# A change to a kernel

A Trainium2 kernel in raw Bass. Each change is traced through the code before it is run; then its result is given, and at the end why.

## The inputs

From the reference program:

~~~python
kernel_name = 'mk_conv_attn_hybrid_d4_conv_nhwc128_c0e06e'
~~~

The reference program's inputs, by name, type and shape:

~~~text
x: float32 [4, 64, 64, 128]
L0_conv_w_qkv: float32 [128, 384]
L0_conv_b_qkv: float32 [384]
L0_conv_w_dw: float32 [384, 1, 3, 3]
L0_conv_b_dw: float32 [384]
L0_conv_pconv_off_w: float32 [4, 32, 32, 3, 3]
L0_conv_w_off: float32 [4, 18, 128]
L0_conv_b_off: float32 [4, 18]
L0_conv_pconv_mask_w: float32 [32, 32, 3, 3]
L0_conv_w_mask: float32 [9, 128]
L0_conv_b_mask: float32 [9]
L0_conv_w_proj: float32 [128, 128]
L0_conv_b_proj: float32 [128]
L1_conv_w_qkv: float32 [128, 384]
L1_conv_w_out: float32 [128, 128]
L1_conv_b_out: float32 [128]
L1_conv_ln_scale: float32 [128]
L2_attn_Wq: float32 [128, 128]
L2_attn_bq: float32 [128]
L2_attn_Wk: float32 [128, 128]
L2_attn_bk: float32 [128]
L2_attn_Wv: float32 [128, 128]
L2_attn_bv: float32 [128]
L2_ffn_gate_w: float32 [64, 128]
L2_ffn_gate_b: float32 [64]
L2_ffn_weight1: float32 [64, 129, 512]
L2_ffn_weight2: float32 [64, 513, 128]
L3_attn_W: float32 [384, 128]
L3_attn_b: float32 [384]
L3_ffn_sigma: float32 [16]
L3_ffn_phi: float32 [4096, 16]
L3_ffn_M_u: float32 [4, 3, 128, 128]
L3_ffn_M_phi_plus: float32 [4, 16, 128, 128]
L3_ffn_M_phi_minus: float32 [4, 16, 128, 128]
L3_ffn_log_weights: float32 [4]
L3_ffn_gumbel: float32 [4]
~~~

## The kernel

This version passes the check below. Parts that the changes do not touch are left out, as marked.

~~~python
from contextlib import ExitStack
import numpy as np
import concourse.bass as bass
from concourse import mybir
F32 = mybir.dt.float32
F32R = mybir.dt.float32r
U32 = mybir.dt.uint32
I32 = mybir.dt.int32
ALU = mybir.AluOpType
ACT = mybir.ActivationFunctionType
AX = mybir.AxisListType.X
P = 128
BATCH, H, W, C = 4, 64, 64, 128
N = H * W
NT = N // P
# ... lines 16 to 21 left out
NG = N // 512
# ... lines 23 to 27 left out
CH = 64
DELTA = 2 * CH - 1
FREQ = 64
def bcast(row, n):
    return row.unsqueeze(0).broadcast_to([n, row.shape[0]])
class Stage:
# ... lines 34 to 42 left out
    def gates(self):
        if Stage.passed is None or Stage.passed[0] is not self.nc:
            Stage.passed = (self.nc, self.nc.alloc_semaphore("passed"))
        return [Stage.passed[1]] * 5
    def sb(self, name, shape, dt=F32):
        return self.ctx.enter_context(self.nc.sbuf_tensor(f"{self.name}_{name}", shape, dt))
    def psum(self, name, shape):
        return self.ctx.enter_context(self.nc.psum_tensor(f"{self.name}_{name}", shape, F32))
    def sem(self, name):
        self.sems.append(self.nc.alloc_semaphore(f"{self.name}_{name}"))
        return self.sems[-1]
class Chain:
    def __init__(self, eng, sem, gate, base=0):
        self.eng, self.sem, self.gate, self.base, self.n = eng, sem, gate, base, 0
# ... lines 57 to 60 left out
def hold(eng, sem, value, gate):
    eng.wait_ge(sem, value)
    if not isinstance(value, int):
        eng.sem_inc(gate, 1)
# ... lines 65 to 84 left out
def project_and_sample_points(nc, x, w_qkv, b_qkv, w_dw, b_dw, pconv_off, pconv_mask, w_off, b_off, w_mask, b_mask,
                              ident, gmean, cy, cx, ctile, base, records, meta):
    with ExitStack() as ctx:
        st = Stage(nc, ctx, "l0a")
        tok = st.sb("tok", [P, NT, C])
# ... lines 90 to 100 left out
        base_s = st.sb("base", [P, GT])
        id_s = st.sb("id", [P, P])
# ... lines 103 to 118 left out
        ps = [st.psum(f"ps{i}", [P, 512]) for i in range(6)]
        ps_s = st.psum("pss", [P, 8])
        s_const = st.sem("const")
        s_zero = st.sem("zero")
        s_border = st.sem("border")
        s_x = st.sem("x")
        s_job = st.sem("job")
# ... lines 126 to 143 left out
        s_gate = st.gates()
# ... lines 145 to 162 left out
        def after(kind, f=None):
# ... lines 164 to 167 left out
        block = ctx.enter_context(nc.Block())
        @block.sync
        def _(sp):
# ... lines 171 to 198 left out
            def load(b):
                tiles = x[one(b), :, :].rearrange("o (t p) c -> (o p) t c", p=P)
# ... lines 201 to 225 left out
        def _(pool):
            pool.memset(pad_k[:, :, :], 0.0).then_inc(s_zero, 1)
            pool.memset(pad_q[:, :, :], 0.0).then_inc(s_zero, 1)
            pool.memset(wa_s[:, :], 0.0).then_inc(s_zero, 1)
            pool.memset(wb_s[:, :], 0.0).then_inc(s_zero, 1)
            pool.memset(wc_s[:, :], 0.0).then_inc(s_zero, 1)
            pool.memset(kv_c[:, :, :], 0.0).then_inc(s_zero, 1)
            pool.wait_ge(s_zero, 6)
            with pool.Fori(0, BATCH) as b:
                hold(pool, s_offs, b * NG + 1, s_gate[1])
                pool.memset(pad_q[:, 0, :], 0.0).then_inc(s_border, 1)
                pool.memset(pad_q[:, PH - 1, :], 0.0).then_inc(s_border, 1)
                pool.memset(pad_q[:, 1:1 + H, 0], 0.0).then_inc(s_border, 1)
                pool.memset(pad_q[:, 1:1 + H, PH - 1], 0.0).then_inc(s_border, 1)
                hold(pool, s_dw, b * 3 + 2, s_gate[1])
                pool.memset(pad_q[2 * HC:3 * HC, 1:1 + H, W - 1], 0.0).then_inc(s_edge, 1)
        @block.tensor
        def _(pe):
            pe.wait_ge(s_const, CONSTS)
            with pe.Fori(0, BATCH) as b:
                hold(pe, s_x, b * 32 + 32, s_gate[2])
                hold(pe, s_offs, b * NG + 1, s_gate[2])
                for n, (kind, at, out) in enumerate(jobs):
# ... lines 249 to 257 left out
                    if kind == "qkv":
                        f, g = at
                        if n == NG:
# ... lines 261 to 263 left out
                            for i in range(3):
                                mm = pe.matmul(ps_s[:, 2 + i:3 + i], wq_s[:, i * P:i * P + P], sc[:, 3:4], start=True, stop=True)
# ... lines 266 to 341 left out
        def _(dve):
# ... lines 343 to 346 left out
            with dve.Fori(0, BATCH) as b:
# ... lines 348 to 381 left out
                for g in range(NG):
                    n = NJ - NG + g
                    hold(dve, s_job, b * NJ + n + 1, s_gate[4])
                    dve.tensor_tensor(off[:, 4 * g:4 * g + 4, :], ps[n % NB][:, :].rearrange("p (t k) -> p t k", k=P)[:, :, 0:OFFS],
                                      bo_s[:, :].unsqueeze(1).broadcast_to([P, 4, OFFS]), ALU.add).then_inc(s_offs, 1)
# ... lines 387 to 418 left out
def sample_and_attend(nc, x, records, meta, w_proj, b_proj, ident, out):
    AHEAD = 4
    with ExitStack() as ctx:
        st = Stage(nc, ctx, "l0b")
        row = [st.sb(f"row{i}", [P, META]) for i in range(AHEAD)]
        res = [st.sb(f"res{i}", [P, C]) for i in range(AHEAD)]
# ... lines 425 to 433 left out
        id_s = st.sb("id", [P, P])
# ... lines 435 to 441 left out
        s_const = st.sem("const")
# ... lines 443 to 452 left out
        s_gate = st.gates()
        STEPS, SCORED, SUMMED = 13, 6, 12
        TILES = BATCH * NT
        block = ctx.enter_context(nc.Block())
        @block.sync
        def _(sp):
            sp.dma_start(id_s[:, :], ident).then_inc(s_const, 16)
            sp.dma_start(wp_s[:, :], w_proj).then_inc(s_const, 16)
            sp.dma_start(bp_s[:, :], b_proj).then_inc(s_const, 16)
            for t in range(TILES):
                s = t % AHEAD
                if t >= AHEAD:
                    sp.wait_ge(s_dve, (t - AHEAD + 1) * STEPS)
                sp.dma_start(row[s][:, :], meta[t, :, :]).then_inc(s_row[s], 16)
                sp.dma_start(res[s][:, :], x[t, :, :]).then_inc(s_row[s], 16)
        @block.gpsimd
        def _(pool):
            def tile(i, s):
                hold(pool, s_row[s], 32 * i + 32, s_gate[1])
                for k in range(GT):
                    pool.indirect_dma_start(out=rec[s % 2][:, k, :], out_offset=None, in_=records,
                                            in_offset=bass.IndirectOffsetOnAxis(ap=row[s][:, k:k + 1].bitcast(U32), axis=0)
                                            ).then_inc(s_rec[s % 2], 16)
            for s in range(AHEAD):
                if s >= 2:
                    pool.wait_ge(s_dve, (s - 2) * STEPS + SUMMED)
                tile(0, s)
            with pool.Fori(1, TILES // AHEAD) as i:
                for s in range(AHEAD):
                    hold(pool, s_dve, (AHEAD * i + s - 2) * STEPS + SUMMED, s_gate[1])
                    tile(i, s)
# ... lines 484 to 522 left out
        def _(act):
            for t in range(TILES):
                s, two = t % AHEAD, t % 2
                act.wait_ge(s_row[s], 32 * (t // AHEAD + 1))
                act.activation(ps_q[two][:, :], row[s][:, QUERY:META], ACT.Copy).then_inc(s_query, 1)
                act.wait_ge(s_dve, t * STEPS + SCORED)
                act.activation(prob[:, :], score[:, :], ACT.Exp).then_inc(s_exp, 1)
                act.wait_ge(s_att, t + 1)
                act.activation(att_c[:, :], ps_a[:, :], ACT.Copy).then_inc(s_attc, 1)
                act.wait_ge(s_dve, (t + 1) * STEPS)
                act.dma_start(out[t, :, :], fin[two][:, :]).then_inc(s_fin[two], 16)
            for s in range(2):
                act.wait_ge(s_fin[s], 16 * (TILES // 2))
        @block.tensor
        def _(pe):
            pe.wait_ge(s_const, 48)
            pe.wait_ge(s_ones, 1)
            for t in range(TILES):
                pe.wait_ge(s_dve, t * STEPS + SUMMED)
                pe.transpose(ps_a[:, :], att_t[:, :], id_s[:, :]).then_inc(s_att, 1)
                pe.wait_ge(s_attc, t + 1)
                pe.matmul(ps_p[:, :], att_c[:, :], wp_s[:, :], start=True, stop=False)
                pe.matmul(ps_p[:, :], ones[:, :], bp_s[:, :], start=False, stop=True).then_inc(s_proj, 1)
def linear_attention_layer(nc, x, w_qkv, w_out, b_out, ln_scale, ident, gmean, out):
    with ExitStack() as ctx:
        st = Stage(nc, ctx, "l1")
        tok = st.sb("tok", [P, NT, C])
# ... lines 550 to 554 left out
        id_s = st.sb("id", [P, P])
# ... lines 556 to 579 left out
        ps = [st.psum(f"ps{i}", [P, 512]) for i in range(6)]
        ps_s = st.psum("pss", [P, 512])
        ps_c = st.psum("psc", [P, 512])
        s_const = st.sem("const")
        s_zero = st.sem("zero")
        s_x = st.sem("x")
        s_job = st.sem("job")
# ... lines 587 to 606 left out
        s_out = st.sem("out")
        s_dve = st.sem("dve")
        s_gate = st.gates()
# ... lines 610 to 614 left out
        block = ctx.enter_context(nc.Block())
        @block.sync
        def _(sp):
# ... lines 618 to 620 left out
            sp.sem_inc(s_out, 1)
            def tiles(dram, b):
                at = slice(b, b + 1) if isinstance(b, int) else bass.ds(b, 1)
                return dram[at, :, :].rearrange("o (t p) c -> (o p) t c", p=P)
            def load(b):
                for h in range(0, P, P // 2):
                    sp.dma_start(tok[h:h + P // 2, :, :], tiles(x, b)[h:h + P // 2, :, :]).then_inc(s_x, 16)
            def store(b):
                for h in range(0, P, P // 2):
                    sp.dma_start(tiles(out, b)[h:h + P // 2, :, :], fin[h:h + P // 2, :, :]).then_inc(s_out, 16)
# ... lines 631 to 637 left out
            sp.wait_ge(s_out, BATCH * 32 + 1)
        @block.tensor
        def _(pe):
            pe.wait_ge(s_const, 6 * 16)
            pe.wait_ge(s_zero, 2)
            with pe.Fori(0, BATCH) as b:
                hold(pe, s_x, b * 32 + 32, s_gate[1])
                hold(pe, s_act, b * NJ + 1, s_gate[1])
                for n, (kind, g) in enumerate(jobs):
# ... lines 647 to 674 left out
                    if kind == "qt":
                        if g == 0:
                            hold(pe, s_act, b * NJ + FIRST["qt"] + 1, s_gate[1])
                            for t in range(NT):
                                mm = pe.matmul(ps_c[:, 0:P], qv[:, t, 1, :], k_t[:, t, :], start=t == 0, stop=t == NT - 1)
                            mm.then_inc(s_ctx, 1)
# ... lines 681 to 695 left out
                    last.then_inc(s_job, 1)
# ... lines 697 to 724 left out
        def _(dve):
            dve.memset(ones[:, :], 1.0).then_inc(s_zero, 1)
            dve.memset(blocks[:, :], 0.0).then_inc(s_zero, 1)
            dve.wait_ge(s_const, 6 * 16)
            dve.wait_ge(s_zero, 2)
            with dve.Fori(0, BATCH) as b:
# ... lines 731 to 763 left out
                step(dve.tensor_tensor(q, q, hm.unsqueeze(3).broadcast_to(per), ALU.subtract))
# ... lines 765 to 769 left out
                step(dve.tensor_tensor(q, q, hs.unsqueeze(3).broadcast_to(per), ALU.mult))
# ... lines 771 to 773 left out
                for h in range(4):
                    r = slice(HC * h, HC * h + HC)
                    ins = dve.tensor_copy(blocks[r, r], ps_c[r, r])
                step(ins)
                dve.sem_inc(s_blk, 1)
                hold(dve, s_mix, b + 1, gate)
                dve.tensor_scalar(mix[:, :], ps_c[:, P:2 * P], ksum[:, :], 1.0 / N, ALU.mult, ALU.mult).then_inc(s_mixc, 1)
                hold(dve, s_act, b * NJ + NJ + 1, gate)
                hold(dve, s_out, b * 32 + 1, gate)
                token_norm(dve, step, gate, k_t, fin, lst, lmv, lve[:, :], lrt[:, :], lsc[:, :], 1e-5, s_lvar, s_lstd, b + 1)
                step(dve.tensor_tensor(fin[:, :, :], fin[:, :, :], ls_s[:, :].unsqueeze(1).broadcast_to([P, NT, C]), ALU.mult))
                step(dve.tensor_tensor(fin[:, :, :], fin[:, :, :], tok[:, :, :], ALU.add))
                dve.sem_inc(s_fin, 1)
# ... lines 787 to 793 stand in the diff
        tok = st.sb("tok", [P, NT, C])
        unit = st.sb("unit", [P, 2, NT, C])
        chan = st.sb("chan", [P, N])
        k_c = st.sb("k_c", [P, N])
        logit = st.sb("logit", [P, N])
        rest = st.sb("rest", [P, N])
        id_s = st.sb("id", [P, P])
        wq_s = st.sb("wq", [P, C])
        wk_s = st.sb("wk", [P, C])
        wv_s = st.sb("wv", [P, C])
        b3_s = st.sb("b3", [P, 3])
        gw_s = st.sb("gw", [P, EXPERTS])
        gb_s = st.sb("gb", [P, 1])
        ones = st.sb("ones", [1, P])
        part = st.sb("part", [P, NG])
# ... lines 809 to 814 left out
        top = st.sb("top", [P, 8])
# ... lines 816 to 822 left out
        ps = [st.psum(f"ps{i}", [P, 512]) for i in range(6)]
        ps_s = st.psum("pss", [P, 512])
        s_const = st.sem("const")
        s_ones = st.sem("ones")
        s_x = st.sem("x")
        s_job = st.sem("job")
# ... lines 829 to 837 left out
        s_mid = st.sem("mid")
# ... lines 839 to 841 left out
        s_pick = st.sem("pick")
        s_pickout = st.sem("pickout")
        s_pool = st.sem("pool")
        s_pooled = st.sem("pooled")
        s_dve = st.sem("dve")
        s_gate = st.gates()
# ... lines 848 to 859 left out
        block = ctx.enter_context(nc.Block())
        def tiles(dram, b):
            return dram[bass.ds(b, 1), :, :].rearrange("o (t p) c -> (o p) t c", p=P)
        @block.sync
        def _(sp):
# ... lines 865 to 868 left out
            for h in range(2):
                sp.dma_start(gb_s[EXPERTS * h:EXPERTS * h + EXPERTS, :], gate_b).then_inc(s_const, 16)
            sp.sem_inc(s_midout, 1)
            sp.sem_inc(s_pickout, 1)
            with sp.Fori(0, BATCH // 2) as pair:
                for h in range(2):
                    hold(sp, s_free, pair * 2 + h + 1, s_gate[0])
                    hold(sp, s_midout, pair * 64 + 32 * h + 1, s_gate[0])
                    for r in (slice(0, P // 2), slice(P // 2, P)):
                        sp.dma_start(tok[r, :, :], tiles(x, pair * 2 + h)[r, :, :]).then_inc(s_x, 16)
                    hold(sp, s_mid, pair * 2 + h + 1, s_gate[0])
                    for r in (slice(0, P // 2), slice(P // 2, P)):
                        sp.dma_start(tiles(mid, pair * 2 + h)[r, :, :], tok[r, :, :]).then_inc(s_midout, 16)
                hold(sp, s_pick, pair + 1, s_gate[0])
                sp.dma_start(picks[:, bass.ds(pair, 1), :].rearrange("p o n -> p (o n)"), logit[:, :]).then_inc(s_pickout, 16)
# ... lines 884 to 887 left out
        def _(pe):
            pe.wait_ge(s_const, 10 * 16)
            pe.wait_ge(s_ones, 1)
            with pe.Fori(0, BATCH // 2) as pair:
                hold(pe, s_act, pair * NA + 1, s_gate[1])
                hold(pe, s_v, pair * ND + 1, s_gate[1])
                for n, (kind, h, g, _) in enumerate(jobs):
# ... lines 895 to 901 left out
                    if g == 0:
# ... lines 903 to 907 left out
                        if kind == "o":
                            hold(pe, s_diag, pair * 2 + h + 1, s_gate[1])
                            pe.matmul(ps_s[:, 0:P], wq_s[:, :], diag[:, :], start=True, stop=True)
                            pe.matmul(ps_s[0:1, P:2 * P], bkv[:, :], id_s[:, :], start=True, stop=True).then_inc(s_scaled, 1)
# ... lines 912 to 932 left out
                    last.then_inc(s_job, 1)
                hold(pe, s_act, pair * NA + NA + 1, s_gate[1])
                for h in range(2):
                    for t in range(NT):
                        mm = pe.matmul(ps_s[:, 256 + 64 * h:320 + 64 * h], unit[:, h, t, :], k_c[:, t * P + 64 * h:t * P + 64 * h + 64],
                                       start=t == 0, stop=t == NT - 1)
                    mm.then_inc(s_pool, 1)
# ... lines 940 to 971 left out
        def _(dve):
# ... lines 973 to 976 left out
            with dve.Fori(0, BATCH // 2) as pair:
                gate = s_gate[3]
                step = Chain(dve, s_dve, gate, pair * DVE_STEPS)
                for h in range(2):
# ... lines 981 to 996 left out
                    step(dve.tensor_scalar(diag[:, :], id_s[:, :], kv[:, :], None, ALU.mult))
# ... lines 998 to 1002 left out
                    for g in range(NG):
                        n = first + 3 * NG + g
                        hold(dve, s_job, pair * NJ + n + 1, gate)
                        t4 = tok[:, 4 * g:4 * g + 4, :].rearrange("p t c -> p (t c)")
                        step(dve.tensor_tensor(t4, t4, ps[n % NB][:, :], ALU.add))
                        dve.sem_inc(s_v, 1)
                    dve.sem_inc(s_mid, 1)
                    token_norm(dve, step, gate, tok, unit[:, h, :, :], lst, lmv, lve[:, :], lrt[:, :], lsc[:, :], 1e-5,
# ... lines 1011 to 1020 left out
                step(dve.match_replace(rest[:, :], top[:, :], logit[:, :], 0.0))
                step(dve.reciprocal(total[:, :], total[:, :]))
                step(dve.tensor_tensor(logit[:, :], logit[:, :], rest[:, :], ALU.subtract))
                step(dve.tensor_scalar(logit[:, :], logit[:, :], total[:, :], None, ALU.mult))
                dve.sem_inc(s_pick, 1)
                for h in range(2):
                    hold(dve, s_pool, pair * 2 + 2, gate)
                    step(dve.tensor_copy(pooled[:, bass.ds(pair * 2 + h, 1), :].rearrange("p o e -> p (o e)"),
                                         ps_s[:, 256 + 64 * h:320 + 64 * h]))
                    dve.sem_inc(s_pooled, 1)
                assert step.n == DVE_STEPS, step.n
# ... lines 1032 to 1166 stand in the diff
        z = st.sb("z", [P, SIZES])
        gu = st.sb("gu", [P, SIZES])
        soft = st.sb("soft", [P, SIZES])
        hard = st.sb("hard", [P, SIZES])
        wgt = st.sb("wgt", [P, SIZES])
        none = st.sb("none", [P, 1])
        peak = st.sb("peak", [P, 1])
        total = st.sb("total", [P, 1])
        sg = st.sb("sg", [P, FILTERS])
        mp = st.sb("mp", [P, 2, SIZES, FILTERS, C])
        mu = st.sb("mu", [P, SIZES, LAGS, C])
        tin = st.sb("tin", [P, SIZES, NT])
        cin = st.sb("cin", [CH, SIZES])
        s_in = st.sem("in")
# ... lines 1181 to 1186 left out
        gate = st.gates()[0]
        block = ctx.enter_context(nc.Block())
        @block.sync
        def _(sp):
            for dst, src in ((z, bcast(log_weights, P)), (gu, bcast(gumbel, P)), (sg, bcast(sigma, P)), (cin, chunk_in)):
                sp.dma_start(dst[:, :], src).then_inc(s_in, 16)
            sp.dma_start(tin[:, :, :], tile_in).then_inc(s_in, 16)
            for i in range(SIZES):
                sp.dma_start(mu[:, i, :, :], m_u[i].rearrange("k d e -> d k e")).then_inc(s_mat, 16)
                for s, m in enumerate((m_plus, m_minus)):
                    sp.dma_start(mp[:, s, i, :, :], m[i].rearrange("k d e -> d k e")).then_inc(s_mat, 16)
            sp.wait_ge(s_end, 1)
        @block.scalar
        def _(act):
            act.wait_ge(s_z, 1)
            act.activation(soft[:, :], z[:, :], ACT.Exp, bias=peak[:, :], accum_out=total[:, :]).then_inc(s_exp, 1)
            for _ in range(2):
                act.activation(sg[:, :], sg[:, :], ACT.Sqrt).then_inc(s_root, 1)
                act.wait_ge(s_root, _ + 1)
        @block.vector
        def _(dve):
            step = Chain(dve, s_dve, gate)
            dve.wait_ge(s_in, 5 * 16)
# ... lines 1210 to 1240 left out
def causal_attention_layer(nc, x, w_t, b_qk, b_v, causal, ident, reverse, tile_mask, mats_u, resid, rev):
    V1 = C + 1
    with ExitStack() as ctx:
        st = Stage(nc, ctx, "l3a")
        tok = st.sb("tok", [P, NT, C])
# ... lines 1246 to 1255 left out
        id_s = st.sb("id", [P, P])
# ... lines 1257 to 1268 left out
        ps = [st.psum(f"ps{i}", [P, 512]) for i in range(8)]
        s_const = st.sem("const")
        s_zero = st.sem("zero")
        s_x = st.sem("x")
        s_job = st.sem("job")
# ... lines 1274 to 1282 left out
        s_res = st.sem("res")
        s_out = st.sem("out")
        s_revout = st.sem("revout")
        s_dve = st.sem("dve")
        s_gate = st.gates()
# ... lines 1288 to 1300 left out
        block = ctx.enter_context(nc.Block())
        def tiles(dram, b):
            at = slice(b, b + 1) if isinstance(b, int) else bass.ds(b, 1)
            return dram[at, :, :].rearrange("o (t p) c -> (o p) t c", p=P)
        HALVES = (slice(0, P // 2), slice(P // 2, P))
        @block.sync
        def _(sp):
# ... lines 1308 to 1311 left out
            def load(b):
                for r in HALVES:
                    sp.dma_start(tok[r, :, :], tiles(x, b)[r, :, :]).then_inc(s_x, 16)
            def store_resid(b):
                hold(sp, s_res, b + 1, s_gate[0])
                for r in HALVES:
                    sp.dma_start(tiles(resid, b)[r, :, :], tok[r, :, :]).then_inc(s_out, 16)
            def store_rev(b):
                hold(sp, s_act, b * NA + NA + 1, s_gate[0])
                for r in HALVES:
                    sp.dma_start(tiles(rev, b)[r, :, :], scr[r, :].rearrange("p (t c) -> p t c", c=C)).then_inc(s_revout, 16)
# ... lines 1323 to 1330 left out
            sp.wait_ge(s_out, BATCH * 32)
            sp.wait_ge(s_revout, BATCH * 32 + 1)
        @block.tensor
        def _(pe):
            pe.wait_ge(s_const, 6 * 16)
            pe.wait_ge(s_zero, 4)
            with pe.Fori(0, BATCH) as b:
                gate = s_gate[1]
                hold(pe, s_act, b * NA + 1, gate)
                for n, (kind, g, _) in enumerate(jobs):
# ... lines 1341 to 1396 left out
                    last.then_inc(s_job, 1)
# ... lines 1398 to 1434 left out
        def _(dve):
            dve.memset(ones[:, :], 1.0).then_inc(s_zero, 1)
            dve.memset(chan[:, 0:2], 0.0).then_inc(s_zero, 1)
            dve.memset(v_t[:, :, C], 1.0).then_inc(s_zero, 1)
            dve.memset(state[:, 0, :], 0.0).then_inc(s_zero, 1)
            dve.wait_ge(s_zero, 4)
            dve.wait_ge(s_const, 6 * 16)
            with dve.Fori(0, BATCH) as b:
# ... lines 1443 to 1475 left out
                part = ratio[:, 0:4, 0:C]
# ... lines 1477 to 1484 left out
                dve.sem_inc(s_res, 1)
                assert step.n == DVE_STEPS, step.n
def spectral_transforms(nc, rev, phi, dft_phi, dft_x, phi_hat, x_hat):
    with ExitStack() as ctx:
        st = Stage(nc, ctx, "l3t")
# ... lines 1490 to 1496 left out
        ps = [st.psum(f"ps{i}", [P, 512]) for i in range(8)]
        s_const = st.sem("const")
        s_in = [st.sem(f"in{i}") for i in range(2)]
        s_job = st.sem("job")
        s_act = st.sem("act")
        s_dve = st.sem("dve")
        s_out = st.sem("out")
        s_used = st.sem("used")
        s_store = [st.sem(f"store{i}") for i in range(2)]
        s_gate = st.gates()
        NX = CH * C // 512
        block = ctx.enter_context(nc.Block())
        @block.sync
        def _(sp):
            sp.dma_start(ph[:, :], phi).then_inc(s_const, 16)
            sp.dma_start(dp[:, :, :], dft_phi).then_inc(s_const, 16)
            sp.dma_start(dx[:, :], dft_x).then_inc(s_const, 16)
            sp.sem_inc(s_used, 2)
            with sp.Fori(0, BATCH // 2) as i:
                for s in range(2):
                    b = 2 * i + s
                    hold(sp, s_used, b + 1, s_gate[0])
                    sp.dma_start(xin[s][:, :], rev[bass.ds(b, 1), :, :].rearrange("o (c s) d -> (o c) (s d)", s=CH)).then_inc(s_in[s], 16)
            sp.wait_ge(s_out, 16 * 4)
            for s in range(2):
                sp.wait_ge(s_store[s], 16 * (BATCH // 2) + 1)
        @block.tensor
        def _(pe):
            pe.wait_ge(s_const, 48)
            for ri in range(2):
                for g in range(4):
                    pe.matmul(ps[4 * ri + g][:, 0:KC], dp[:, ri, :], ph[:, g * KC:g * KC + KC], start=True, stop=True).then_inc(s_job, 1)
            with pe.Fori(0, BATCH // 2) as i:
                for s in range(2):
                    b = 2 * i + s
                    hold(pe, s_in[s], 16 * i + 16, s_gate[1])
                    for g in range(NX):
                        hold(pe, s_act if g % 2 == 0 else s_dve, b * (NX // 2) + g // 2 + 1, s_gate[1])
                        pe.matmul(ps[g % 8][:, :], dx[:, :], xin[s][:, g * 512:g * 512 + 512], start=True, stop=True).then_inc(s_job, 1)
        def take(eng, own, store, parity):
            for ri in range(2):
                for g in range(parity, 4, 2):
                    eng.wait_ge(s_job, 4 * ri + g + 1)
                    store(hat[:, ri, g * KC:g * KC + KC], ps[4 * ri + g][:, 0:KC]).then_inc(own, 1)
        def take_image(eng, own, store, parity, gate, i, s):
            b = 2 * i + s
            for g in range(parity, NX, 2):
# ... lines 1544 to 1546 left out
                store(xout[s][:, g * 512:g * 512 + 512], ps[g % 8][:, :]).then_inc(own, 1)
        @block.scalar
        def _(act):
# ... lines 1550 to 1554 left out
            for ri in range(2):
                for pl in range(2):
                    act.dma_start(phi_hat[ri, :, :, pl, :], hat[CH * pl:CH * pl + CH, ri, :].rearrange("w (k j) -> w k j", j=DELTA)).then_inc(s_out, 16)
            with act.Fori(0, BATCH // 2) as i:
                for s in range(2):
# ... lines 1560 to 1563 left out
                    act.sem_inc(s_used, 1)
                    act.dma_start(x_hat[bass.ds(b, 1), :, :].rearrange("o w n -> (o w) n"), xout[s][:, :]).then_inc(s_store[s], 16)
        @block.vector
        def _(dve):
            take(dve, s_dve, lambda o, i: dve.tensor_copy(o, i), 1)
            with dve.Fori(0, BATCH // 2) as i:
                for s in range(2):
                    take_image(dve, s_dve, lambda o, q: dve.tensor_copy(o, q), 1, s_gate[3], i, s)
def spectral_products(nc, x_hat, phi_hat, mats, ident, y_hat):
    KG, KN = 4, FILTERS // 4
    HALF = CH // 2
    with ExitStack() as ctx:
        st = Stage(nc, ctx, "l3p")
# ... lines 1577 to 1586 left out
        id_s = st.sb("id", [P, P])
        ps = [st.psum(f"ps{i}", [P, 512]) for i in range(4)]
        ps_y = [st.psum(f"psy{i}", [P, 512]) for i in range(2)]
        ps_t = [st.psum(f"pst{i}", [P, 512]) for i in range(2)]
        s_const = st.sem("const")
        s_mat = st.sem("mat")
        s_in = [st.sem(f"in{i}") for i in range(2)]
# ... lines 1594 to 1599 left out
        s_tr = st.sem("tr")
        s_ys = st.sem("ys")
        s_out = [st.sem(f"out{i}") for i in range(2)]
        s_gate = st.gates()
# ... lines 1604 to 1608 left out
        block = ctx.enter_context(nc.Block())
        @block.sync
        def _(sp):
            sp.dma_start(id_s[:, :], ident).then_inc(s_const, 16)
            row = FILTERS * 2 * DELTA
            with sp.Fori(0, PAIRS) as i:
                for s in range(2):
                    w = 2 * i + s
                    hold(sp, s_pool, (w + 1) * SPLITS, s_gate[0])
                    for ri in range(2):
                        for copy in range(2):
                            r = slice(CH * copy + HALF * ri, CH * copy + HALF * ri + HALF)
                            sp.dma_start(xr[s][r, :, :, :].rearrange("p b q c -> p b (q c)"),
                                         x_hat[:, ri, bass.ds(w, 1), :, :].rearrange("b o (j q) d -> (o j) b (q d)", q=2)).then_inc(s_in[s], 16)
                        for q in range(2):
                            r = slice(CH * q + HALF * ri, CH * q + HALF * ri + HALF)
                            window = bass.AP(phi_hat.tensor, (ri * FREQ + w) * row + q, [[2, HALF], [DELTA, 2 * FILTERS], [1, CH]])
                            sp.dma_start(fr[s][r, :, :], window).then_inc(s_in[s], 16)
# ... lines 1627 to 1648 left out
        def _(pe):
# ... lines 1650 to 1653 left out
            def conv(w, s, kg, j):
# ... lines 1655 to 1658 left out
                for part in (1, 0):
                    mm = pe.matmul(ps[j % 4][:, :], xs[s][part][:, b, q, :], fs[s][q][:, :, kg * 2 * KN:(kg + 1) * 2 * KN, :].rearrange("p a k t -> p a (k t)"),
                                   start=part == 1, stop=part == 0)
                mm.then_inc(s_conv, 1)
# ... lines 1663 to 1667 left out
            def mixed(w, s, kg, following):
# ... lines 1669 to 1678 left out
                mm.then_inc(s_mix, 1)
            def transposes(w, s):
                hold(pe, s_yt, w + 3, gate)
                hold(pe, s_ys, w + 1, gate)
                for b in range(BATCH):
                    mm = pe.transpose(ps_t[s][:, b * P:b * P + P], yt[s][:, b * P:b * P + P], id_s[:, :])
                mm.then_inc(s_tr, 1)
# ... lines 1686 to 1708 left out
        def _(act):
            gate = s_gate[3]
            act.sem_inc(s_yt, 2)
            def sums(w, s):
# ... lines 1713 to 1716 left out
            def store(w, s):
                hold(act, s_ys, w + 3, gate)
                for ri in range(2):
                    r = slice(CH * ri, CH * ri + CH)
                    at = slice(w, w + 1) if isinstance(w, int) else bass.ds(w, 1)
                    act.dma_start(y_hat[:, ri, at, :, :].rearrange("b o s d -> (o s) b d"), ys[s][r, :, :]).then_inc(s_out[s], 16)
# ... lines 1723 to 1741 left out
        def _(dve):
# ... lines 1743 to 1746 left out
            dve.sem_inc(s_tr, 2)
            dve.sem_inc(s_out[0], 1)
            dve.sem_inc(s_out[1], 1)
# ... lines 1750 to 1760 left out
            def copy_out(w, s, stored):
                hold(dve, s_tr, w + 3, gate)
                hold(dve, s_out[s], stored, gate)
                dve.tensor_copy(ys[s][:, :, :].rearrange("p b c -> p (b c)"), ps_t[s][:, :]).then_inc(s_ys, 1)
# ... lines 1765 to 1777 left out
            for s in range(2):
                dve.wait_ge(s_out[s], 32 * PAIRS + 1)
def spectral_return(nc, y_hat, dft_y, chunk_mask, resid, out):
    with ExitStack() as ctx:
        st = Stage(nc, ctx, "l3r")
        yin = [st.sb(f"yin{i}", [P, CH * C]) for i in range(2)]
        tok = [st.sb(f"tok{i}", [CH, CH * C]) for i in range(2)]
        dy = st.sb("dy", [P, CH])
        ps = [st.psum(f"ps{i}", [P, 512]) for i in range(4)]
        s_const = st.sem("const")
        s_in = [st.sem(f"in{i}") for i in range(2)]
        s_job = st.sem("job")
        s_add = st.sem("add")
        s_out = [st.sem(f"out{i}") for i in range(2)]
        s_gate = st.gates()
        NX = CH * C // 512
        block = ctx.enter_context(nc.Block())
# ... lines 1795 to 1797 left out
        def _(sp):
            sp.dma_start(dy[:, :], dft_y).then_inc(s_const, 16)
            for s in range(2):
                sp.sem_inc(s_out[s], 1)
            with sp.Fori(0, BATCH // 2) as i:
                for s in range(2):
                    b = 2 * i + s
                    hold(sp, s_out[s], 16 * i + 1, s_gate[0])
                    sp.dma_start(yin[s][:, :], y_hat[bass.ds(b, 1), :, :, :, :].rearrange("b a w s d -> (b a w) (s d)")).then_inc(s_in[s], 16)
                    sp.dma_start(tok[s][:, :], chunks(resid, b)).then_inc(s_in[s], 16)
        @block.tensor
        def _(pe):
            pe.wait_ge(s_const, 16)
            with pe.Fori(0, BATCH // 2) as i:
                for s in range(2):
                    hold(pe, s_in[s], 32 * i + 32, s_gate[1])
                    for g in range(NX):
                        hold(pe, s_add, (2 * i + s) * NX + g + 1, s_gate[1])
                        pe.matmul(ps[g % 4][0:CH, :], dy[:, :], yin[s][:, g * 512:g * 512 + 512], start=True, stop=True).then_inc(s_job, 1)
        @block.vector
        def _(dve):
            dve.sem_inc(s_add, 4)
            with dve.Fori(0, BATCH // 2) as i:
                for s in range(2):
                    for g in range(NX):
                        hold(dve, s_job, (2 * i + s) * NX + g + 1, s_gate[2])
                        t = tok[s][:, g * 512:g * 512 + 512]
                        dve.scalar_tensor_tensor(t, ps[g % 4][0:CH, :], chunk_mask[:, :], t, ALU.mult, ALU.add).then_inc(s_add, 1)
        @block.scalar
        def _(act):
            with act.Fori(0, BATCH // 2) as i:
                for s in range(2):
                    b = 2 * i + s
                    hold(act, s_add, (b + 1) * NX + 4, s_gate[3])
                    act.dma_start(chunks(out, b), tok[s][:, :]).then_inc(s_out[s], 16)
            for s in range(2):
                act.wait_ge(s_out[s], 16 * (BATCH // 2) + 1)
def host_constants():
# ... lines 1836 to 1845 left out
    base = np.broadcast_to(TH + 1 + np.repeat(np.arange(GROUPS), TAPS) * TH * TH, (P, GT)).astype(np.float32)
    w = np.arange(FREQ)
    c65 = np.arange(CH + 1)
    turn = 2 * np.pi * np.outer(c65, w) / (2 * FREQ)
# ... lines 1850 to 1857 left out
    dft_y = np.concatenate([item0(2 * cos, one), item0(-2 * sin, alt)], 1)[:CH].T / (2 * FREQ)
# ... lines 1859 to 1861 left out
    tile_in = np.broadcast_to(np.arange(NT)[None, :] < (NT >> np.arange(SIZES))[:, None], (P, SIZES, NT))
# ... lines 1863 to 1866 left out
def l0_arrays(i):
    a = {n: np.asarray(i["L0_conv_" + n]) for n in ("w_qkv", "b_qkv", "w_dw", "b_dw", "pconv_off_w", "w_off", "b_off", "pconv_mask_w", "w_mask", "b_mask", "w_proj", "b_proj")}
    return dict(
        l0_w_qkv=a["w_qkv"], l0_b_qkv=a["b_qkv"].reshape(3, P).T, l0_w_dw=a["w_dw"].reshape(3 * C, TAPS), l0_b_dw=a["b_dw"].reshape(3, P).T,
        l0_pconv_off=a["pconv_off_w"].transpose(4, 2, 3, 0, 1).reshape(3 * HC, 3, GROUPS * HC),
        l0_pconv_mask=a["pconv_mask_w"].transpose(3, 1, 2, 0).reshape(3 * HC, 3, HC),
        l0_w_off=a["w_off"].transpose(2, 0, 1), l0_b_off=a["b_off"].reshape(-1),
        l0_w_mask=a["w_mask"].T, l0_b_mask=a["b_mask"], l0_w_proj=a["w_proj"], l0_b_proj=a["b_proj"].reshape(1, C))
# ... lines 1875 to 1882 left out
                      out.rearrange("b (t p) c -> (b t) p c", p=P))
def l1_arrays(i):
    return dict(l1_w_qkv=i["L1_conv_w_qkv"], l1_w_out=i["L1_conv_w_out"], l1_b_out=np.asarray(i["L1_conv_b_out"]).reshape(1, C),
                l1_ln_scale=i["L1_conv_ln_scale"])
def layer1(nc, x, out, A):
    linear_attention_layer(nc, x, A["l1_w_qkv"], A["l1_w_out"], A["l1_b_out"], A["l1_ln_scale"], A["ident"], A["gmean"], out)
def l2_arrays(i):
    a = {n: np.asarray(i["L2_" + n]) for n in ("attn_Wq", "attn_bq", "attn_Wk", "attn_bk", "attn_Wv", "attn_bv", "ffn_gate_w",
                                               "ffn_gate_b", "ffn_weight1", "ffn_weight2")}
    return dict(
# ... lines 1893 to 1899 stand in the diff
    with nc.sbuf_tensor("l2_pooled", [P, BATCH, EXPERTS], F32) as pooled:
        gate_layer(nc, x, A["l2_wq_t"], A["l2_wk"], A["l2_wv"], A["l2_bq"], A["l2_bk"], A["l2_bv"], A["l2_gate_t"], A["l2_gate_b"],
                   A["ident"], mid, picks, pooled)
        expert_layer(nc, mid, picks, pooled, A["l2_w1"], A["l2_b1"], A["l2_w2"], A["l2_b2"], A["ident"], out)
def l3_arrays(i):
    a = {n: np.asarray(i["L3_" + n]) for n in ("attn_W", "attn_b", "ffn_sigma", "ffn_phi", "ffn_M_u", "ffn_M_phi_plus", "ffn_M_phi_minus",
                                               "ffn_log_weights", "ffn_gumbel")}
    phi = a["ffn_phi"]
    at = CH * np.arange(CH + 1)[:, None] + np.arange(DELTA)[None, :] - (CH - 1)
    padded = np.zeros((N + 2 * CH, FILTERS), phi.dtype)
    padded[CH:CH + N] = phi
    return dict(
        l3_w_t=a["attn_W"].T, l3_b_qk=a["attn_b"][:2 * C].reshape(2, C).T, l3_b_v=a["attn_b"][2 * C:].reshape(1, C),
        l3_sigma=a["ffn_sigma"], l3_phi=padded[at + CH].transpose(0, 2, 1).reshape(CH + 1, FILTERS * DELTA),
        l3_m_u=a["ffn_M_u"], l3_m_plus=a["ffn_M_phi_plus"], l3_m_minus=a["ffn_M_phi_minus"],
        l3_log_weights=a["ffn_log_weights"], l3_gumbel=a["ffn_gumbel"])
def layer3(nc, x, out, A):
    resid = nc.dram_tensor("l3_resid", (BATCH, N, C), F32).ap()
    rev = nc.dram_tensor("l3_rev", (BATCH, N, C), F32).ap()
# ... lines 1919 to 1922 left out
        st = Stage(nc, ctx, "l3")
# ... lines 1924 to 1952 left out
~~~

## The check

Each version is built for the chip and then run in the instruction-level simulator with its race detector on. The run must end, and the outputs must be finite and agree with the reference within bounds. A version can fail by a data race, a semaphore race, a deadlock, NaN or inf, wrong values, a read of memory that it has not written, or a refusal by the build. The simulator fills memory that was never written with NaN and refuses most reads of bytes that still belong to an earlier tile.

## Change 1, to the kernel above

~~~diff
--- before.py
+++ after.py
@@ -787,7 +787,6 @@
                 assert step.n == DVE_STEPS, step.n
 EXPERTS, HIDDEN = 64, 512
 HCH = HIDDEN // P
-EB = 8
 def gate_layer(nc, x, wq_t, wk, wv, bq, bk, bv, gate_t, gate_b, ident, mid, picks, pooled):
     with ExitStack() as ctx:
         st = Stage(nc, ctx, "l2a")
@@ -1032,135 +1031,170 @@
 def expert_layer(nc, mid, picks, pooled, w1, b1, w2, b2, ident, out):
     with ExitStack() as ctx:
         st = Stage(nc, ctx, "l2b")
-        NE = EXPERTS // EB
-        w1_s = [st.sb(f"w1{i}", [P, EB, HIDDEN]) for i in range(2)]
-        w2_s = [st.sb(f"w2{i}", [P, EB, HCH, C]) for i in range(2)]
-        b1_s = st.sb("b1", [P, EXPERTS, HCH])
-        b2_s = st.sb("b2", [P, EXPERTS])
-        hid = st.sb("hid", [P, EB, HCH, BATCH])
-        act_h = st.sb("act_h", [P, EB, HCH, BATCH])
-        res_t = st.sb("res_t", [P, BATCH, EXPERTS])
+        QUADS = EXPERTS // 4
+        RING = 5
+        w1_s = [st.sb(f"w1{i}", [P, 4, HIDDEN]) for i in range(RING)]
+        w2_s = [st.sb(f"w2{i}", [P, 4, HCH, C]) for i in range(RING)]
+        b1_s = st.sb("b1", [EXPERTS, HIDDEN])
+        b2_s = st.sb("b2", [EXPERTS, C])
+        pool_s = st.sb("pool", [P, EXPERTS, 32])
+        sel = st.sb("sel", [EXPERTS, EXPERTS, 32])
+        act_h = [st.sb(f"act_h{i}", [P, HCH, P]) for i in range(2)]
+        act_t = [st.sb(f"act_t{i}", [P, HCH, P]) for i in range(2)]
+        res_q = st.sb("res_q", [P, QUADS, C])
         res = st.sb("res", [P, BATCH, C])
-        pick = st.sb("pick", [P, N])
-        tok = st.sb("tok", [P, NT, C])
+        pick = st.sb("pick", [P, BATCH // 2, N])
+        tok = [st.sb(f"tok{i}", [P, 2, NT, C]) for i in range(2)]
         id_s = st.sb("id", [P, P])
-        ps_h = st.psum("psh", [P, 512])
-        ps_o = st.psum("pso", [P, 512])
-        ps_r = st.psum("psr", [P, 512])
-        ps = [st.psum(f"ps{i}", [P, 512]) for i in range(4)]
+        ps_h = [st.psum(f"psh{i}", [P, 512]) for i in range(2)]
+        ps_t = [st.psum(f"pst{i}", [P, 512]) for i in range(2)]
+        ps_o = [st.psum(f"pso{i}", [P, C]) for i in range(2)]
+        ps = ps_h + ps_t
         s_const = st.sem("const")
         s_zero = st.sem("zero")
-        s_w = [st.sem(f"w{i}") for i in range(2)]
-        s_used = st.sem("used")
+        s_pad = st.sem("pad")
+        s_w1 = [st.sem(f"w1{i}") for i in range(RING)]
+        s_w2 = [st.sem(f"w2{i}") for i in range(RING)]
         s_h = st.sem("h")
-        s_hb = st.sem("hb")
         s_gelu = st.sem("gelu")
+        s_t = st.sem("t")
+        s_tc = st.sem("tc")
         s_o = st.sem("o")
-        s_ob = st.sem("ob")
-        s_tr = st.sem("tr")
+        s_oc = st.sem("oc")
         s_res = st.sem("res")
-        s_in = st.sem("in")
+        s_in = [st.sem(f"in{i}") for i in range(2)]
         s_pk = st.sem("pk")
         s_job = st.sem("job")
         s_add = st.sem("add")
         s_out = st.sem("out")
-        s_gate = st.gates()
+        JOBS = NT // 2
         block = ctx.enter_context(nc.Block())
         def tiles(dram, b):
-            return dram[bass.ds(b, 1), :, :].rearrange("o (t p) c -> (o p) t c", p=P)
+            return dram[b, :, :].rearrange("(t p) c -> p t c", p=P)
         @block.sync
         def _(sp):
             sp.dma_start(id_s[:, :], ident).then_inc(s_const, 16)
-            sp.dma_start(b1_s[:, :, :], b1).then_inc(s_const, 16)
+            sp.dma_start(b1_s[:, :], b1).then_inc(s_const, 16)
             sp.dma_start(b2_s[:, :], b2).then_inc(s_const, 16)
-            sp.sem_inc(s_used, 2)
-            with sp.Fori(0, NE // 2) as i:
-                for s in range(2):
-                    e = (2 * i + s) * EB
-                    hold(sp, s_used, 2 * i + s + 1, s_gate[0])
-                    sp.dma_start(w1_s[s][:, :, :], w1[bass.ds(e, EB), 0:C, :].rearrange("e d h -> d e h")).then_inc(s_w[s], 16)
-                    sp.dma_start(w2_s[s][:, :, :, :].rearrange("p e k o -> p e (k o)"),
-                                 w2[bass.ds(e, EB), 0:HIDDEN, :].rearrange("e (p k) o -> p e (k o)", k=HCH)).then_inc(s_w[s], 16)
-            sp.sem_inc(s_out, 1)
-            with sp.Fori(0, BATCH // 2) as pair:
-                hold(sp, s_add, pair * 2 * NG + 1, s_gate[0])
-                sp.dma_start(pick[:, :], picks[:, bass.ds(pair, 1), :].rearrange("p o n -> p (o n)")).then_inc(s_pk, 16)
+            for q in range(QUADS):
+                r = q % RING
+                if q >= RING:
+                    sp.wait_ge(s_h, q - RING + 1)
+                sp.dma_start(w1_s[r][:, :, :], w1[4 * q:4 * q + 4, 0:C, :].rearrange("e d h -> d e h")).then_inc(s_w1[r], 16)
+                if q >= RING:
+                    sp.wait_ge(s_o, q - RING + 1)
+                sp.dma_start(w2_s[r][:, :, :, :].rearrange("p e k o -> p e (k o)"),
+                             w2[4 * q:4 * q + 4, 0:HIDDEN, :].rearrange("e (p k) o -> p e (k o)", k=HCH)).then_inc(s_w2[r], 16)
+            for pair in range(BATCH // 2):
+                sp.dma_start(pick[:, pair, :], picks[:, pair, :]).then_inc(s_pk, 16)
                 for h in range(2):
-                    b = 2 * pair + h
-                    hold(sp, s_out, b * 32 + 1, s_gate[0])
-                    for r in (slice(0, P // 2), slice(P // 2, P)):
-                        sp.dma_start(tok[r, :, :], tiles(mid, b)[r, :, :]).then_inc(s_in, 16)
-                    hold(sp, s_add, b * NG + NG + 1, s_gate[0])
-                    for r in (slice(0, P // 2), slice(P // 2, P)):
-                        sp.dma_start(tiles(out, b)[r, :, :], tok[r, :, :]).then_inc(s_out, 16)
-            sp.wait_ge(s_out, 32 * BATCH + 1)
+                    sp.dma_start(tok[pair][:, h, :, :], tiles(mid, 2 * pair + h)).then_inc(s_in[pair], 16)
+            for b in range(BATCH):
+                if b % 2 == 0:
+                    sp.wait_ge(s_oc, QUADS)
+                    sp.wait_ge(s_zero, 1)
+                for j in range(4):
+                    r = EXPERTS * (b % 2) + j
+                    sp.dma_start(res[r:r + EXPERTS - 3:4, b, :], res_q[32 * j + b:32 * j + b + 1, :, :]).then_inc(s_res, 16)
+            for pair in range(BATCH // 2):
+                for part in range(4):
+                    sp.wait_ge(s_add, pair * JOBS + (part + 1) * JOBS // 4)
+                    t = slice(part * NT // 4, part * NT // 4 + NT // 4)
+                    for h in range(2):
+                        sp.dma_start(tiles(out, 2 * pair + h)[:, t, :], tok[pair][:, h, t, :]).then_inc(s_out, 16)
+            sp.wait_ge(s_out, 16 * 4 * BATCH)
         @block.tensor
         def _(pe):
             pe.wait_ge(s_const, 48)
-            with pe.Fori(0, NE // 2) as i:
-                for s in range(2):
-                    j = 2 * i + s
-                    hold(pe, s_w[s], 32 * i + 32, s_gate[1])
-                    for e in range(EB):
-                        for k in range(HCH):
-                            mm = pe.matmul(ps_h[:, (e * HCH + k) * BATCH:(e * HCH + k + 1) * BATCH], w1_s[s][:, e, k:HIDDEN:HCH],
-                                           pooled[:, :, bass.ds(j * EB + e, 1)].rearrange("p b o -> p (b o)"), start=True, stop=True)
-                    mm.then_inc(s_h, 1)
-                    hold(pe, s_gelu, j + 1, s_gate[1])
-                    for e in range(EB):
-                        for k in range(HCH):
-                            mm = pe.matmul(ps_o[:, e * BATCH:(e + 1) * BATCH], w2_s[s][:, e, k, :], act_h[:, e, k, :],
-                                           start=k == 0, stop=k == HCH - 1)
-                    mm.then_inc(s_o, 1)
-                    hold(pe, s_ob, j + 1, s_gate[1])
+            pe.wait_ge(s_pad, 3)
+            def hidden(q):
+                r = q % RING
+                if q >= 2:
+                    pe.wait_ge(s_gelu, q - 1)
+                pe.matmul(ps_h[q % 2][:, :], sel[:, 4 * q:4 * q + 4, :].rearrange("p e m -> p (e m)"),
+                          b1_s[:, :], start=True, stop=False)
+                pe.wait_ge(s_w1[r], 16 * (q // RING + 1))
+                for j in range(4):
+                    mm = pe.matmul(ps_h[q % 2][32 * j:32 * j + 32, :], pool_s[:, 4 * q + j, :], w1_s[r][:, j, :],
+                                   start=False, stop=j == 3, tile_position=(0, 32 * j))
+                mm.then_inc(s_h, 1)
+            def turn(q):
+                pe.wait_ge(s_gelu, q + 1)
+                if q >= 2:
+                    pe.wait_ge(s_tc, q - 1)
+                for k in range(HCH):
+                    mm = pe.transpose(ps_t[q % 2][:, k * P:k * P + P], act_h[q % 2][:, k, :], id_s[:, :])
+                mm.then_inc(s_t, 1)
+            def answer(q):
+                r = q % RING
+                if q >= 2:
+                    pe.wait_ge(s_oc, q - 1)
+                pe.matmul(ps_o[q % 2][:, :], sel[:, 4 * q:4 * q + 4, :].rearrange("p e m -> p (e m)"),
+                          b2_s[:, :], start=True, stop=False)
+                pe.wait_ge(s_w2[r], 16 * (q // RING + 1))
+                pe.wait_ge(s_tc, q + 1)
+                for k in range(HCH):
+                    for j in range(4):
+                        mm = pe.matmul(ps_o[q % 2][32 * j:32 * j + 32, :], act_t[q % 2][:, k, 32 * j:32 * j + 32], w2_s[r][:, j, k, :],
+                                       start=False, stop=k == HCH - 1 and j == 3, tile_position=(0, 32 * j))
+                mm.then_inc(s_o, 1)
+            for q in range(QUADS + 2):
+                if q < QUADS:
+                    hidden(q)
+                if 1 <= q <= QUADS:
+                    turn(q - 1)
+                if q >= 2:
+                    answer(q - 2)
+            pe.wait_ge(s_res, 16 * 4 * BATCH)
             for pair in range(BATCH // 2):
-                mm = pe.transpose(ps_r[:, pair * C:pair * C + C], res_t[:, 2 * pair:2 * pair + 2, :].rearrange("p b e -> p (b e)"),
-                                  id_s[:, :])
-            mm.then_inc(s_tr, 1)
-            pe.wait_ge(s_res, BATCH)
-            with pe.Fori(0, BATCH // 2) as pair:
-                hold(pe, s_pk, 16 * pair + 16, s_gate[1])
-                for h in range(2):
-                    for g in range(NG):
-                        n = h * NG + g
-                        hold(pe, s_add, pair * 2 * NG + max(0, n - 3) + 1, s_gate[1])
-                        for t in range(4):
-                            i = 4 * g + t
-                            mm = pe.matmul(ps[n % 4][:, t * P:t * P + P], pick[:, i * P:i * P + P],
-                                           res[:, bass.ds(2 * pair + h, 1), :].rearrange("p o c -> p (o c)"), start=True, stop=True)
-                        mm.then_inc(s_job, 1)
+                pe.wait_ge(s_pk, 16 * pair + 16)
+                for g in range(JOBS):
+                    n = pair * JOBS + g
+                    if n >= 4:
+                        pe.wait_ge(s_add, n - 3)
+                    for t in range(2):
+                        i = 2 * g + t
+                        mm = pe.matmul(ps[n % 4][:, t * 2 * C:t * 2 * C + 2 * C], pick[:, pair, i * P:i * P + P],
+                                       res[:, 2 * pair:2 * pair + 2, :].rearrange("p b c -> p (b c)"), start=True, stop=True)
+                    mm.then_inc(s_job, 1)
         @block.scalar
         def _(act):
-            with act.Fori(0, NE) as j:
-                hold(act, s_hb, j + 1, s_gate[2])
-                act.activation(act_h[:, :, :, :], hid[:, :, :, :], ACT.Gelu).then_inc(s_gelu, 1)
+            for q in range(QUADS):
+                act.wait_ge(s_h, q + 1)
+                if q >= 2:
+                    act.wait_ge(s_t, q - 1)
+                act.activation(act_h[q % 2][:, :, :].rearrange("p k m -> p m k"), ps_h[q % 2][:, :].rearrange("p (m k) -> p m k", k=HCH),
+                               ACT.Gelu).then_inc(s_gelu, 1)
+        @block.gpsimd
+        def _(pool):
+            pool.memset(res[:, :, :], 0.0).then_inc(s_zero, 1)
         @block.vector
         def _(dve):
-            dve.memset(res[:, :, :], 0.0).then_inc(s_zero, 1)
+            dve.memset(pool_s[:, :, :], 0.0).then_inc(s_pad, 1)
+            dve.wait_ge(s_pad, 1)
+            dve.tensor_copy(pool_s[:, :, 0:BATCH], pooled[:, :, :].rearrange("p b e -> p e b")).then_inc(s_pad, 1)
             dve.wait_ge(s_const, 48)
-            dve.sem_inc(s_add, 1)
-            with dve.Fori(0, NE) as j:
-                hold(dve, s_h, j + 1, s_gate[3])
-                dve.tensor_tensor(hid[:, :, :, :], ps_h[:, 0:EB * HCH * BATCH].rearrange("p (e k b) -> p e k b", k=HCH, b=BATCH),
-                                  b1_s[:, bass.ds(j * EB, EB), :].unsqueeze(3).broadcast_to([P, EB, HCH, BATCH]),
-                                  ALU.add).then_inc(s_hb, 1)
-                hold(dve, s_o, j + 1, s_gate[3])
-                dve.tensor_tensor(res_t[:, :, bass.ds(j * EB, EB)], ps_o[:, 0:EB * BATCH].rearrange("p (e b) -> p b e", b=BATCH),
-                                  b2_s[:, bass.ds(j * EB, EB)].unsqueeze(1).broadcast_to([P, BATCH, EB]), ALU.add).then_inc(s_ob, 1)
-                dve.sem_inc(s_used, 1)
-            dve.wait_ge(s_tr, 1)
-            dve.wait_ge(s_zero, 1)
-            for b in range(BATCH):
-                r = slice(EXPERTS * (b % 2), EXPERTS * (b % 2) + EXPERTS)
-                dve.tensor_copy(res[r, b, :], ps_r[r, (b // 2) * C:(b // 2) * C + C]).then_inc(s_res, 1)
-            with dve.Fori(0, BATCH // 2) as pair:
-                for h in range(2):
-                    hold(dve, s_in, (2 * pair + h) * 32 + 32, s_gate[3])
-                    for g in range(NG):
-                        n = h * NG + g
-                        hold(dve, s_job, pair * 2 * NG + n + 1, s_gate[3])
-                        t4 = tok[:, 4 * g:4 * g + 4, :].rearrange("p t c -> p (t c)")
-                        dve.tensor_tensor(t4, t4, ps[n % 4][:, :], ALU.add).then_inc(s_add, 1)
+            dve.tensor_copy(sel[:, :, :], id_s[0:EXPERTS, 0:EXPERTS].unsqueeze(2).broadcast_to([EXPERTS, EXPERTS, 32])).then_inc(s_pad, 1)
+            def copy(q):
+                dve.wait_ge(s_t, q + 1)
+                if q >= 2:
+                    dve.wait_ge(s_o, q - 1)
+                dve.tensor_copy(act_t[q % 2][:, :, :].rearrange("p k m -> p (k m)"), ps_t[q % 2][:, :]).then_inc(s_tc, 1)
+            def keep(q):
+                dve.wait_ge(s_o, q + 1)
+                dve.tensor_copy(res_q[:, q, :], ps_o[q % 2][:, :]).then_inc(s_oc, 1)
+            for q in range(QUADS + 1):
+                if q < QUADS:
+                    copy(q)
+                if q >= 1:
+                    keep(q - 1)
+            for pair in range(BATCH // 2):
+                dve.wait_ge(s_in[pair], 32)
+                for g in range(JOBS):
+                    n = pair * JOBS + g
+                    dve.wait_ge(s_job, n + 1)
+                    sums = tok[pair][:, :, 2 * g:2 * g + 2, :]
+                    dve.tensor_tensor(sums, sums, ps[n % 4][:, :].rearrange("p (t b c) -> p b t c", t=2, b=2), ALU.add).then_inc(s_add, 1)
 def choose_candidate(nc, log_weights, gumbel, sigma, m_plus, m_minus, m_u, tile_in, chunk_in, mats, mats_u, tile_mask, chunk_mask):
     with ExitStack() as ctx:
         st = Stage(nc, ctx, "l3c")
@@ -1893,7 +1927,7 @@
         l2_wq_t=a["attn_Wq"].T, l2_wk=a["attn_Wk"], l2_wv=a["attn_Wv"], l2_bq=a["attn_bq"].reshape(C, 1),
         l2_bk=a["attn_bk"].reshape(C, 1), l2_bv=a["attn_bv"].reshape(C, 1), l2_gate_t=a["ffn_gate_w"].T,
         l2_gate_b=a["ffn_gate_b"].reshape(-1, 1), l2_w1=a["ffn_weight1"], l2_w2=a["ffn_weight2"],
-        l2_b1=a["ffn_weight1"][:, C, :].reshape(EXPERTS, P, HCH).transpose(1, 0, 2), l2_b2=a["ffn_weight2"][:, HIDDEN, :].T)
+        l2_b1=a["ffn_weight1"][:, C, :], l2_b2=a["ffn_weight2"][:, HIDDEN, :])
 def layer2(nc, x, out, A):
     mid = nc.dram_tensor("l2_mid", (BATCH, N, C), F32).ap()
     picks = nc.dram_tensor("l2_picks", (P, BATCH // 2, N), F32).ap()
~~~

### Trace

1. The diff in order.
- `EB` is removed.
- In `expert_layer`, the weight buffers become rings of `RING = 5` tiles of four experts. `b1_s` and `b2_s` are laid out by expert. New tiles are `pool_s`, `sel`, `act_t`, `res_q`; `pick` and `tok` hold both pairs; `hid` and `res_t` go.
- PSUM becomes two `ps_h`, two `ps_t` and two `[P, C]` `ps_o`. New semaphores are `s_pad`, `s_w1[r]`, `s_w2[r]`, `s_t`, `s_tc`, `s_oc` and `s_in[pair]`; the gates go.
- The SP, PE, ACT and DVE programs are unrolled in Python, and a Pool block is added.
- The host arrays `l2_b1` and `l2_b2` become plain slices.

2. Removed name `EB`: the printed uses were all inside `expert_layer`, and the new body has none. `hold` disappears with the dynamic loops, so every wait value is now a Python integer, and no gate is needed in this stage.

3. Host shapes. `l2_b1` is `[64, 512]`, matching `b1_s[EXPERTS, HIDDEN]`; `l2_b2` is `[64, 128]`, matching `b2_s`. `ps_h` column h = m*4 + k is bias index h and column h of `w1_s`. ACT's view `(m k)` stores it as `act_h[:, k, m]`. After the transpose, partition m holds hidden unit 4m+k, and `w2_s` loaded by `(p k)` puts row 4p+k at partition p. The indices agree.

4. Weight ring. Trips q=0..4 load slots 0..4 with no wait. At q=5, `wait_ge(s_h, 1)` follows `hidden(0)`, the last reader of `w1_s[0]`; `wait_ge(s_o, 1)` follows `answer(0)`. Last trip q=15: slot 0, waits of 11, and `hidden(15)` wants 16*4 = 64 on `s_w1[0]`. Slot 0 is loaded at q=0,5,10,15, which makes 64. Each slot has one transfer in flight. SP's program order does not starve PE, because q=5's load needs only `answer(0)`, reached at PE trip 2, whose operands are loaded already.

5. PE, ACT and DVE pipeline. `hidden(2)` waits `s_gelu` 1, the release of `ps_h[0]`. ACT q=2 waits `s_t` 1, so `act_h[0]` has been transposed. `turn(2)` waits `s_tc` 1. DVE `copy(2)` waits `s_o` 1, which comes from `answer(0)` at PE trip 2; that needs `s_tc` 1 from `copy(0)`. `answer(2)` waits `s_oc` 1 from `keep(0)` at DVE trip 1. At the end, PE q=17 runs `answer(15)`, waiting `s_oc` 14 and `s_tc` 16. DVE `copy(15)` needs `s_t` 16 and `s_o` 14, both from earlier PE work. No cycle appears.

6. Accumulation. The selector matmul has `start=True` on all 128 partitions and the whole output, setting the bits; the four 32-partition matmuls then add in distinct quadrants. The Trainium skill, "PSUM — Partial Sum Buffer", describes exactly this: without the first flag, set bits accumulate. `sel` row e is 1 for expert e over 32 columns, so the bias lands on the right quadrant. Rows past `BATCH` in each group are bias alone, finite. `pool_s` is zeroed, waited on, then filled; PE waits `s_pad` 3. Tile starts 0, 32, 64, 96 match the outputs.

7. Are `ps_o[0]` and `ps_o[1]` in separate banks? Each takes 512 bytes, so both would fit one 2 KiB bank if packed. DVE `keep(0)` reads one while PE `answer(1)` may write the other, since only q>=2 waits on `s_oc`. The printed lines do not say how raw PSUM tensors are placed. This stays open as a possible conflict.

8. Result gather. For b=3, j=3, r=67: `res[67:128:4]` gives 16 partitions, the source is partition 99 with 16 by 128 elements. Counts match. `s_oc` 16 and `s_zero` 1 come before, and PE waits the full `s_res` 256.

9. `s_pk`: SP issues both `pick` loads with no wait between, and PE for pair 0 waits 16. Can the second load help meet it? "DMA: Bandwidth & Descriptors" warns that two DMAs sharing one semaphore can fill each other's count, since completion is not ordered by the issuing queue. Whether the wait on `s_res` covers the `pick` data is left open. On its count alone the first wait is therefore not tied to `pick[:, 0, :]`: a possible semaphore race. `s_in[pair]` waits its own full 32, and that one is sound.

10. Tail. PSUM columns are (t, b, c); DVE reads `p b t c`, matching `tok[pair][:, :, 2g:2g+2, :]`. JOBS=16; stores wait 4, 8, 12, 16, then 20 to 32. `ps[0..3]` reuse in this phase is covered by `s_add`, and earlier users are finished by `s_oc` 16.

11. SBUF bytes per partition, all live together:
- `w1_s`: 5 * 4*512*4 = 40960
- `w2_s`: 5 * 4*4*128*4 = 40960, running 81920
- `b1_s` 2048, `b2_s` 512: 84480
- `pool_s` 64*32*4 = 8192, `sel` 8192: 100864
- `act_h` 4096, `act_t` 4096: 109056
- `res_q` 16*128*4 = 8192: 117248
- `res` 2048: 119296
- `pick` 2*4096*4 = 32768: 152064
- `tok` 2 * 2*32*128*4 = 65536: 217600
- `id_s` 512: 218112
- `pooled`, still open around the call, 4*64*4 = 1024: 219136.

12. The limit. "SBUF — State Buffer" gives 224 KiB active less 16 KiB of descriptor scratch, about 208 KiB or 212992 bytes. The total is 6144 bytes above. Tiles with 64 partitions still take their bytes on every partition. The scratch is needed, since Pool issues `indirect_dma_start` in layer 0. The old stage held about 104 KiB, so nothing earlier tested this. Only a smaller scratch, which no printed line sets, would let 219136 fit under 229376.

13. Ranking. The space overrun is independent of schedule and is met while the kernel is built, ahead of the `s_pk` count and the possible shared bank. The forecast is a refusal for lack of SBUF.

Verdict before the run: the build refuses it (chance of passing: 15 in 100).

### Result

The version was refused by the build.

~~~text
AssertionError: ran out of SBUF while allocating tensor l2b_tok1 (dt.float32[128, 2, 32, 128]); need 32768B, have 26976B (base=202368, top=229344)
  line 1973, in build: layer2(nc, x2, x3, A)
  line 1937, in layer2: expert_layer(nc, mid, picks, pooled, A["l2_w1"], A["l2_b1"], A["l2_w2"], A["l2_b2"], A["ident"], out)
  line 1047, in expert_layer: tok = [st.sb(f"tok{i}", [P, 2, NT, C]) for i in range(2)]
  line 48, in sb: return self.ctx.enter_context(self.nc.sbuf_tensor(f"{self.name}_{name}", shape, dt))
~~~

## Why change 1 failed

Another version passed the same check. Against the failing version:

~~~diff
--- before.py
+++ after.py
@@ -1032,7 +1032,7 @@
     with ExitStack() as ctx:
         st = Stage(nc, ctx, "l2b")
         QUADS = EXPERTS // 4
-        RING = 5
+        RING = 4
         w1_s = [st.sb(f"w1{i}", [P, 4, HIDDEN]) for i in range(RING)]
         w2_s = [st.sb(f"w2{i}", [P, 4, HCH, C]) for i in range(RING)]
         b1_s = st.sb("b1", [EXPERTS, HIDDEN])
@@ -1063,7 +1063,7 @@
         s_oc = st.sem("oc")
         s_res = st.sem("res")
         s_in = [st.sem(f"in{i}") for i in range(2)]
-        s_pk = st.sem("pk")
+        s_pk = [st.sem(f"pk{i}") for i in range(2)]
         s_job = st.sem("job")
         s_add = st.sem("add")
         s_out = st.sem("out")
@@ -1086,7 +1086,7 @@
                 sp.dma_start(w2_s[r][:, :, :, :].rearrange("p e k o -> p e (k o)"),
                              w2[4 * q:4 * q + 4, 0:HIDDEN, :].rearrange("e (p k) o -> p e (k o)", k=HCH)).then_inc(s_w2[r], 16)
             for pair in range(BATCH // 2):
-                sp.dma_start(pick[:, pair, :], picks[:, pair, :]).then_inc(s_pk, 16)
+                sp.dma_start(pick[:, pair, :], picks[:, pair, :]).then_inc(s_pk[pair], 16)
                 for h in range(2):
                     sp.dma_start(tok[pair][:, h, :, :], tiles(mid, 2 * pair + h)).then_inc(s_in[pair], 16)
             for b in range(BATCH):
@@ -1116,7 +1116,7 @@
                 pe.wait_ge(s_w1[r], 16 * (q // RING + 1))
                 for j in range(4):
                     mm = pe.matmul(ps_h[q % 2][32 * j:32 * j + 32, :], pool_s[:, 4 * q + j, :], w1_s[r][:, j, :],
-                                   start=False, stop=j == 3, tile_position=(0, 32 * j))
+                                   start=False, stop=True, tile_position=(0, 32 * j))
                 mm.then_inc(s_h, 1)
             def turn(q):
                 pe.wait_ge(s_gelu, q + 1)
@@ -1136,7 +1136,7 @@
                 for k in range(HCH):
                     for j in range(4):
                         mm = pe.matmul(ps_o[q % 2][32 * j:32 * j + 32, :], act_t[q % 2][:, k, 32 * j:32 * j + 32], w2_s[r][:, j, k, :],
-                                       start=False, stop=k == HCH - 1 and j == 3, tile_position=(0, 32 * j))
+                                       start=False, stop=k == HCH - 1, tile_position=(0, 32 * j))
                 mm.then_inc(s_o, 1)
             for q in range(QUADS + 2):
                 if q < QUADS:
@@ -1147,7 +1147,7 @@
                     answer(q - 2)
             pe.wait_ge(s_res, 16 * 4 * BATCH)
             for pair in range(BATCH // 2):
-                pe.wait_ge(s_pk, 16 * pair + 16)
+                pe.wait_ge(s_pk[pair], 16)
                 for g in range(JOBS):
                     n = pair * JOBS + g
                     if n >= 4:
~~~

The build ran out of SBUF, which the message states directly. Names are allocated in code order.

With `RING = 5`, the `w1_s` and `w2_s` rings take 5 × 8192 bytes each, 81920 together. `b1_s` to `pick`, as the trace lists them, bring this to 152064, and `tok0` adds 32768, giving 184832. `pooled`, still open in `layer2`, adds 1024: 185856.

The message gives base 202368, which is 16512 more. That is likely the 16 KiB descriptor scratch plus 128 bytes no printed line names. From 202368 to top 229344 leaves 26976, but `tok1` needs 32768: 5792 short. `id_s`, 512 bytes, was still to come, so the stage is 6304 bytes over.

The repair's `RING = 4` drops one `w1_s` and one `w2_s` tile, 16384 bytes. The base at `tok1` becomes 185984, `tok1` ends at 218752 and `id_s` at 219264, below 229344. This cures the overrun.

The deciding rule is that all tiles open at once must fit a partition. The limit of 229344 comes from the message; the skill page on SBUF gives 224 KiB active with 16 KiB reserved.

On a chip. The build refuses this version, so no program exists and nothing reaches a chip.

The trace in hindsight. The forecast was right, decided by steps 11 and 12. The sum of 219136 recounts correctly, and so does 6144 against the nominal 212992; the message's numbers make the overrun 6304.

Step 12 is false in "about 104 KiB": the old stage's tiles sum to 104192 bytes, 101.75 KiB. Its "nothing earlier tested this" rests on one stage, while the sizes of others are left out.

Step 12's doubt about a smaller scratch is settled by the base of 202368. Step 7's doubt about `ps_o` is not settled by the refusal; the passing version keeps that layout and passes the simulator. Step 9's shared `s_pk` was not run in the failing version, and the passing version does not have it.

To carry over. When a change deepens a weight ring and holds both pairs' buffers at once, add every live tile in bytes per partition, including tiles the caller keeps open, and compare with 224 KiB less the 16 KiB scratch.
